# # Weight loading, rounding and splitting at start-up: column pieces for Wq and Wk, bias loads divided in two, new order of the preamble on SP, ACT and DVE

A Trainium2 kernel in raw Bass, reviewed for correctness before it was run.

## The reference

~~~python
import numpy as np
import jax
import jax.numpy as jnp
def _softmax(x, axis=-1):
    return jax.nn.softmax(x, axis=axis)
def _gelu(x):
    return jax.nn.gelu(x, approximate=True)
def _silu(x):
    return jax.nn.silu(x)
def _sigmoid(x):
    return jax.nn.sigmoid(x)
def _layernorm(x, axis=-1, eps=1e-05):
    m = jnp.mean(x, axis=axis, keepdims=True)
    v = jnp.var(x, axis=axis, keepdims=True)
    return (x - m) / jnp.sqrt(v + eps)
def _scatter_add(tgt, idx, src, axis=0):
    return tgt.at[idx].add(src)
def _segment_sum(src, seg, n):
    return jax.ops.segment_sum(src, seg, n)
kernel_name = 'mk_adj_resnorm_d1_adj_r2_d5b27e'
def setup_inputs(seed: int=0):
    np.random.seed(seed)
    _w = jnp.asarray
    def _rec_inputs():
        import jax
        import jax.numpy as jnp
        _gk = jax.random.key(seed)
        x = -0.0001538 + 1 * jax.random.normal(jax.random.fold_in(_gk, 1), (128, 128, 384), jnp.float32)
        _a = jax.random.bernoulli(jax.random.fold_in(_gk, 2), 0.03125, (128, 128, 128))
        _a = jnp.logical_or(_a, jnp.eye(128, dtype=bool))
        adj = _a
        return (x, adj)
    x, adj = _rec_inputs()
    def _L0_gnn_setup():
        import jax, jax.numpy as jnp
        import numpy as np
        B, S, H = (4, 1024, 384)
        NUM_HEADS = 6
        HEAD_SIZE = H // NUM_HEADS
        NEG = -9000000000000000.0
        def _heads(x):
            b, s, _ = x.shape
            return x.reshape(b, s, NUM_HEADS, HEAD_SIZE).transpose(0, 2, 1, 3)
        key = jax.random.key(seed)
        ks = jax.random.split(key, 10)
        seq_inputs = jax.random.normal(ks[0], (B, S, H), dtype=jnp.float32)
        gm = jax.random.randint(ks[1], (B, S, S), 0, 2) > 0
        graph_mask = gm | jnp.eye(S, dtype=bool)[None]
        sc = 1.0 / np.sqrt(H)
        Wq = jax.random.normal(ks[2], (H, H), dtype=jnp.float32) * sc
        bq = jnp.zeros((H,), dtype=jnp.float32)
        Wk = jax.random.normal(ks[3], (H, H), dtype=jnp.float32) * sc
        bk = jnp.zeros((H,), dtype=jnp.float32)
        Wv = jax.random.normal(ks[4], (H, H), dtype=jnp.float32) * sc
        bv = jnp.zeros((H,), dtype=jnp.float32)
        Wf = jax.random.normal(ks[5], (H, H), dtype=jnp.float32) * sc
        bf = jnp.zeros((H,), dtype=jnp.float32)
        return {'seq_inputs': seq_inputs, 'Wq': Wq, 'bq': bq, 'Wk': Wk, 'bk': bk, 'Wv': Wv, 'bv': bv, 'Wf': Wf, 'bf': bf, 'graph_mask': graph_mask}
    _L0_gnn_all = _L0_gnn_setup()
    _L0_gnn_in = {k: v for k, v in _L0_gnn_all.items() if k in ('Wq', 'bq', 'Wk', 'bk', 'Wv', 'bv', 'Wf', 'bf')}
    del _L0_gnn_all
    return {'x': x, 'adj': adj, 'L0_gnn_Wq': _L0_gnn_in['Wq'], 'L0_gnn_bq': _L0_gnn_in['bq'], 'L0_gnn_Wk': _L0_gnn_in['Wk'], 'L0_gnn_bk': _L0_gnn_in['bk'], 'L0_gnn_Wv': _L0_gnn_in['Wv'], 'L0_gnn_bv': _L0_gnn_in['bv'], 'L0_gnn_Wf': _L0_gnn_in['Wf'], 'L0_gnn_bf': _L0_gnn_in['bf']}
def reference(x, adj, L0_gnn_Wq, L0_gnn_bq, L0_gnn_Wk, L0_gnn_bk, L0_gnn_Wv, L0_gnn_bv, L0_gnn_Wf, L0_gnn_bf):
    import jax
    import jax.numpy as jnp
    def _L0_gnn_ref(seq_inputs, Wq, bq, Wk, bk, Wv, bv, Wf, bf, graph_mask):
        import jax, jax.numpy as jnp
        import numpy as np
        B, S, H = (4, 1024, 384)
        NUM_HEADS = 6
        HEAD_SIZE = H // NUM_HEADS
        NEG = -9000000000000000.0
        def _heads(x):
            b, s, _ = x.shape
            return x.reshape(b, s, NUM_HEADS, HEAD_SIZE).transpose(0, 2, 1, 3)
        q = _heads(seq_inputs @ Wq + bq)
        k = _heads(seq_inputs @ Wk + bk)
        v = _heads(seq_inputs @ Wv + bv)
        scores = jnp.einsum('bhqd,bhkd->bhqk', q, k) / np.sqrt(HEAD_SIZE)
        bias = jnp.where(graph_mask, 0.0, NEG)[:, None]
        probs = jax.nn.softmax(scores + bias, axis=-1)
        ctx = jnp.einsum('bhqk,bhkd->bhqd', probs, v)
        ctx = ctx.transpose(0, 2, 1, 3).reshape(seq_inputs.shape[0], seq_inputs.shape[1], H)
        return ctx @ Wf + bf
    x = _layernorm(x + _L0_gnn_ref(x, L0_gnn_Wq, L0_gnn_bq, L0_gnn_Wk, L0_gnn_bk, L0_gnn_Wv, L0_gnn_bv, L0_gnn_Wf, L0_gnn_bf, adj), axis=-1)
    return x
_drawn_inputs = setup_inputs
def setup_inputs(seed=0):
    import zlib
    import numpy as np
    out = dict(_drawn_inputs(seed))
    spreads = {'L0_gnn_bq': (0.0, 0.1),
     'L0_gnn_bk': (0.0, 0.1),
     'L0_gnn_bv': (0.0, 0.1),
     'L0_gnn_bf': (0.0, 0.1)}
    factors = {}
    for name, (base, spread) in spreads.items():
        noise = np.random.default_rng([zlib.crc32(name.encode()), seed]).standard_normal(out[name].shape)
        drawn = base * np.exp(spread * noise) if base else spread * noise
        out[name] = jnp.asarray(drawn.astype(out[name].dtype))
    for name, factor in factors.items():
        out[name] = (out[name] * factor).astype(out[name].dtype)
    return out
~~~

## The kernel before

This version passed the check below.

~~~python
from contextlib import ExitStack
import concourse.bass as bass
from concourse import mybir
ALU = mybir.AluOpType
ACT = mybir.ActivationFunctionType
AX = mybir.AxisListType
F32 = mybir.dt.float32
F32R = mybir.dt.float32r
U8 = mybir.dt.uint8
P = 128
BATCH = 128
SEQ = 128
HID = 384
HEADS = 6
HEAD = HID // HEADS
KC = HID // P
MATS = HEADS // 2
GROUP = 4
GTOK = GROUP * SEQ
GROUPS = BATCH // GROUP
PAIRS = BATCH // 2
TURN = 4
BANK = 512
BLK = 32
BLOCKS = SEQ // BLK
MASKED = -9000000000000000.0
LOWEST = -3.0e38
SCALE = 1.0 / HEAD ** 0.5
EPS = 1e-5
LAG = 2
AHEAD = 2
X_AHEAD = 4
BLOCKS_AHEAD = 6
X_LEAD = 3
STORE_LAG = 3
X_RING = 8
V_RING = 8
Y_RING = 4
PT_RING = 4
OUT_RING = 8
BY_MATMUL = 2 * GROUP
QK_JOBS = [("q", 0), ("k", 0), ("q", 1), ("k", 1), ("k", 2), ("q", 2)]
NJ = len(QK_JOBS)
HALF = NJ // 2
WARM_UPS = {-1: 8, 0: 7, 3: 12}
DMA = 16
def real(n, count):
    return not isinstance(n, int) or 0 <= n < count
def past(eng, sem, n, per=1):
    value = (n + 1) * per
    if isinstance(value, int) and value <= 0:
        return
    eng.wait_ge(sem, value)
def run_steps(eng, step, last, turns=PAIRS // TURN - 1):
    for p in range(-X_AHEAD, TURN):
        step(p // TURN, p % TURN)
    with eng.Fori(1, turns) as i:
        for c in range(TURN):
            step(i, c)
    for p in range(turns * TURN, last):
        step(p // TURN, p % TURN)
def attention_block(nc, x, adj, wq, bq, wk, bk, wv, bv, wf, bf, out):
    ctx = ExitStack()
    with ctx:
        def sb(name, shape, dt=F32):
            return ctx.enter_context(nc.sbuf_tensor(name, shape, dt))
        def sem(name):
            return ctx.enter_context(nc.semaphore(name))
        x_in = sb("x_in", [P, X_RING, HID])
        x_bias = sb("x_bias", [P, X_RING, HID])
        x_blocks = sb("x_blocks", [P, 2, KC, GROUP * BLOCKS, BLK])
        xT = sb("xT", [P, 2, KC, SEQ])
        xT_hi = sb("xT_hi", [P, 2, KC, GTOK], F32R)
        xT_lo = sb("xT_lo", [P, 2, KC, GTOK], F32R)
        w_hi = {m: sb(f"w{m}_hi", [P, KC, HID], F32R) for m in "qkvf"}
        w_lo = {m: sb(f"w{m}_lo", [P, KC, HID], F32R) for m in "qkvf"}
        qT = sb("qT", [P, 2, MATS, GTOK])
        kT = sb("kT", [P, 2, MATS, GTOK])
        v_sb = sb("v_sb", [P, V_RING, HID])
        adj_u8 = sb("adj_u8", [P, 2, GROUP, SEQ], U8)
        mask_bias = sb("mask_bias", [P, 2, SEQ])
        s_mask = sb("s_mask", [P, 2, HEADS, SEQ])
        probs = sb("probs", [P, 2, HEADS, SEQ])
        row_max = sb("row_max", [P, 2, HEADS])
        neg_max = sb("neg_max", [P, 2, HEADS])
        row_sum = sb("row_sum", [P, 2, HEADS])
        inv_sum = sb("inv_sum", [P, 2, HEADS])
        p_turned = sb("p_turned", [P, 2, BLOCKS, HEADS, BLK])
        pT = sb("pT", [P, PT_RING, BLOCKS, HEADS, BLK])
        p_out = nc.dram_tensor("p_out", (OUT_RING, P, HEADS * SEQ), F32).ap()
        cT_hi = sb("cT_hi", [P, 2, KC, SEQ], F32R)
        cT_lo = sb("cT_lo", [P, 2, KC, SEQ], F32R)
        y_sb = sb("y_sb", [P, Y_RING, HID])
        w_raw = {"q": y_sb[:, 0:KC, :]}
        for m, later in (("k", s_mask), ("v", probs), ("f", pT[:, :, :, :, :].rearrange("p n a h j -> p n a (h j)"))):
            w_raw[m] = later[:, :, :, :].rearrange("p a h k -> p (a h k)")[:, 0:KC * HID].rearrange(
                "p (c n) -> p c n", n=HID)
        stats = sb("stats", [P, 2, 6])
        mean_var = sb("mean_var", [P, 2, 2])
        var_eps = sb("var_eps", [P, 2, 1])
        rstd = sb("rstd", [P, 2, 1])
        minus_half = sb("minus_half", [P, 1])
        ident = sb("ident", [P, P])
        bq_col = sb("bq_col", [P, KC])
        bk_col = sb("bk_col", [P, KC])
        bv_col = sb("bv_col", [P, KC])
        bv_wide = p_turned[:, 0, 0:2, :, :].rearrange("p b h j -> p (b h j)").rearrange("p (c s) -> p c s", c=KC)
        bf_row = sb("bf_row", [P, HID])
        bias_row = sb("bias_row", [P, HID])
        def ps(name, banks):
            return ctx.enter_context(nc.psum_tensor(name, [P, banks * BANK], F32))
        scores_ps = ps("scores_ps", 4)
        qk_ps = [ps("qk_ps0", 1), ps("qk_ps1", 1)]
        cov_ps = [ps("cov_ps0", 1), ps("cov_ps1", 1)]
        def apart(eng):
            eng.nop(nofuse=True)
        def score_cols(e, h):
            first = (2 * e + h % 2) * BANK + h // 2 * SEQ
            return slice(first, first + SEQ)
        def tokens(n):
            return slice(n % GROUP * SEQ, (n % GROUP + 1) * SEQ)
        def chunks(ap):
            return ap[:, 0:HID].rearrange("p (c s) -> p c s", c=KC)
        def by_matmul(n):
            return isinstance(n, int) and n < BY_MATMUL
        def xT_bank(n):
            return scores_ps[:, n % 4 * BANK:(n % 4 + 1) * BANK]
        def xT_source(n, e):
            return chunks(xT_bank(n)) if by_matmul(n) else xT[:, e, :, :]
        x_loaded = [sem(f"x_loaded{n}") for n in range(X_RING)]
        x_blocks_loaded = [sem(f"x_blocks_loaded{n}") for n in range(2)]
        adj_loaded = [sem(f"adj_loaded{n}") for n in range(2)]
        y_stored = [sem(f"y_stored{n}") for n in range(Y_RING)]
        p_stored = [sem(f"p_stored{n}") for n in range(2)]
        pT_landed = [sem(f"pT_landed{n}") for n in range(PT_RING)]
        w_loaded = {m: sem(f"w{m}_loaded") for m in "qkvf"}
        biases_loaded = sem("biases_loaded")
        half_ready = sem("half_ready")
        ident_ready = sem("ident_ready")
        w_split = {m: sem(f"w{m}_split") for m in "qkvf"}
        w_hi_ready = {m: sem(f"w{m}_hi_ready") for m in "qkvf"}
        bv_widened = sem("bv_widened")
        bias_mm = sem("bias_mm")
        bias_row_ready = sem("bias_row_ready")
        scores_done = sem("scores_done")
        v_done = sem("v_done")
        out_done = sem("out_done")
        qk_done = sem("qk_done")
        ctx_done = sem("ctx_done")
        xT_done = sem("xT_done")
        cT_split = sem("cT_split")
        xT_split = sem("xT_split")
        x_turned = sem("x_turned")
        blocks_turned = sem("blocks_turned")
        max_found = sem("max_found")
        max_negated = sem("max_negated")
        sum_inverted = sem("sum_inverted")
        y_added = sem("y_added")
        y_stats = sem("y_stats")
        y_aggr = sem("y_aggr")
        var_ready = sem("var_ready")
        cT_hi_ready = sem("cT_hi_ready")
        xT_hi_ready = sem("xT_hi_ready")
        exp_done = sem("exp_done")
        v_copied = sem("v_copied")
        qk_copied = sem("qk_copied")
        masked_ready = sem("masked_ready")
        x_biased = sem("x_biased")
        probs_ready = sem("probs_ready")
        rstd_ready = sem("rstd_ready")
        y_ready = sem("y_ready")
        last_y_ready = sem("last_y_ready")
        def load_weight(eng, m, w):
            eng.dma_start(w_raw[m][:, :, :], w.rearrange("(c p) n -> p c n", p=P)).then_inc(w_loaded[m], DMA)
        def load_biases(eng):
            for dst, b in ((bq_col, bq), (bk_col, bk), (bv_col, bv)):
                eng.dma_start(dst[:, :], b.rearrange("(c p) -> p c", p=P), allow_slow_non_contiguous=True
                              ).then_inc(biases_loaded, DMA)
            eng.dma_start(bf_row[:, :], bf.rearrange("(a n) -> a n", a=1).broadcast_to([P, HID])
                          ).then_inc(biases_loaded, DMA)
        block = ctx.enter_context(nc.Block())
        @block.sync
        def _(sp):
            def load_x(n, slot):
                past(sp, x_biased, n - X_RING)
                if isinstance(n, int):
                    past(sp, xT_done, min(n - X_RING, BY_MATMUL - 1))
                sp.dma_start(x_in[:, slot, :], x[bass.ds(n, 1), :, :].rearrange("b p d -> p (b d)")
                             ).then_inc(x_loaded[slot], DMA)
            def load_x_blocks(i, c, half):
                g = 2 * i + (c + BLOCKS_AHEAD) // 2
                slot = (c + BLOCKS_AHEAD) // 2 % 2
                past(sp, x_turned, (g - 2) * GROUP + GROUP - 1 - BY_MATMUL)
                rows = x[bass.ds(g * GROUP, GROUP), :, :].rearrange("n (a j) d -> j (n a) d", j=BLK)
                for m in range(half * KC * BLOCKS // 2, (half + 1) * KC * BLOCKS // 2):
                    k, b = m // BLOCKS, m % BLOCKS
                    first = k * P + b * BLK
                    sp.dma_start(x_blocks[b * BLK:(b + 1) * BLK, slot, k, :, :],
                                 rows[:, :, first:first + BLK]).then_inc(x_blocks_loaded[slot], DMA)
            def store_blocks(c, e, n):
                past(sp, blocks_turned, n)
                sp.dma_start(p_out[(2 * c + e) % OUT_RING], p_turned[:, e, :, :, :].rearrange("p b h j -> p (b h j)")
                             ).then_inc(p_stored[e], DMA)
            def load_blocks(i, c, e, n):
                slot = (2 * c + e) % PT_RING
                past(sp, p_stored[e], TURN * i + c, per=DMA)
                for b in range(BLOCKS):
                    sp.dma_start(pT[b * BLK:(b + 1) * BLK, slot, :, :, :].rearrange("i a h j -> i a (h j)"),
                                 p_out[(2 * c + e) % OUT_RING].rearrange(
                                     "(a i) (b f) -> b i a f", a=BLOCKS, b=BLOCKS)[b]
                                 ).then_inc(pT_landed[slot], DMA)
            def step(i, c):
                p = TURN * i + c
                if isinstance(p, int) and p == -X_AHEAD:
                    for n in range(GROUP):
                        load_x(n, n)
                    load_weight(sp, "k", wk)
                    load_biases(sp)
                    sp.wait_ge(w_loaded["k"], DMA)
                    for n in range(GROUP, GROUP + 2):
                        load_x(n, n)
                    load_weight(sp, "v", wv)
                    for n in range(GROUP + 2, BY_MATMUL):
                        load_x(n, n)
                    load_weight(sp, "f", wf)
                if real(p + X_LEAD, PAIRS) and not by_matmul(2 * (p + X_LEAD)):
                    for e in range(2):
                        load_x(2 * (p + X_LEAD) + e, (2 * (c + X_LEAD) + e) % X_RING)
                if c % 2 == 0 and real(p + 2, PAIRS):
                    g, slot = 2 * i + c // 2 + 1, (c // 2 + 1) % 2
                    past(sp, masked_ready, 2 * (p - 1) + 1)
                    sp.dma_start(adj_u8[:, slot, :, :],
                                 adj[bass.ds(g * GROUP, GROUP), :, :].rearrange("b q k -> q b k")
                                 ).then_inc(adj_loaded[slot], DMA)
                if real(p - 1, PAIRS):
                    load_blocks(i, c - 1, 1, 2 * (p - 1) + 1)
                if real(p - STORE_LAG, PAIRS):
                    for e in range(2):
                        n = 2 * (p - STORE_LAG) + e
                        slot = (2 * (c - STORE_LAG) + e) % Y_RING
                        if isinstance(n, int) and n == BATCH - 1:
                            sp.wait_ge(last_y_ready, 1)
                        else:
                            past(sp, y_ready, n)
                        sp.dma_start(out[bass.ds(n, 1), :, :].rearrange("b p d -> p (b d)"), y_sb[:, slot, :]
                                     ).then_inc(y_stored[slot], DMA)
                if real(p, PAIRS):
                    store_blocks(c, 0, 2 * p)
                if real(p + BLOCKS_AHEAD, PAIRS) and not by_matmul(2 * (p + BLOCKS_AHEAD - c % 2)):
                    load_x_blocks(i, c, c % 2)
                if real(p, PAIRS):
                    load_blocks(i, c, 0, 2 * p)
                    store_blocks(c, 1, 2 * p + 1)
            run_steps(sp, step, PAIRS + STORE_LAG, PAIRS // TURN - 2)
            for slot in range(Y_RING):
                sp.wait_ge(y_stored[slot], DMA * (BATCH // Y_RING))
        @block.tensor
        def _(pe):
            def split_product(dst, pairs, done, n_chunks=KC):
                for k in range(n_chunks):
                    s_hi, s_lo, m_hi, m_lo = pairs(k)
                    nc.tensor.matmul(dst, s_hi, m_hi, start=k == 0, stop=False)
                    nc.tensor.matmul(dst, s_hi, m_lo, start=False, stop=False)
                    last = nc.tensor.matmul(dst, s_lo, m_hi, start=False, stop=k == n_chunks - 1)
                last.then_inc(done, 1)
            def scores(i, c, e, n):
                par = c // 2 % 2
                if e == 0:
                    past(pe, qk_copied, 2 * i + c // 2, per=NJ)
                    if isinstance(n, int) and n == 0:
                        past(pe, xT_split, BY_MATMUL - 1)
                        pe.wait_ge(bias_row_ready, 1)
                past(pe, max_found, n - 2)
                tok = tokens(2 * c + e)
                for h in range(HEADS):
                    rows = slice(h % 2 * HEAD, (h % 2 + 1) * HEAD)
                    last = nc.tensor.matmul(scores_ps[:, score_cols(e, h)], qT[rows, par, h // 2, tok],
                                            kT[rows, par, h // 2, tok], start=True, stop=True)
                last.then_inc(scores_done, 1)
            def ctx_product(i, c, p, e):
                n, at = 2 * (p - LAG) + e, 2 * (c - LAG) + e
                past(pe, pT_landed[at % PT_RING], 2 * i + at // PT_RING, per=BLOCKS * DMA)
                if isinstance(p, int) and p - 1 + AHEAD >= PAIRS:
                    past(pe, y_added, n - 2)
                else:
                    past(pe, v_copied, 2 * (p - 1 + AHEAD) + e)
                dst = cov_ps[e]
                for h in range(HEADS):
                    half = h % 2 * HEAD
                    last = nc.tensor.matmul(dst[half:half + HEAD, h // 2 * SEQ:(h // 2 + 1) * SEQ],
                                            v_sb[:, at % V_RING, h * HEAD:(h + 1) * HEAD],
                                            pT[:, at % PT_RING, :, h, :], start=True, stop=True)
                last.then_inc(ctx_done, 1)
            def qk_product(i, c, j):
                mat, m = QK_JOBS[j]
                g, par = 2 * i + (c + AHEAD) // 2, (c + AHEAD) // 2 % 2
                if isinstance(g, int) and g == 0:
                    past(pe, w_split[mat], m)
                past(pe, xT_split, g * GROUP + GROUP - 1)
                past(pe, qk_copied, g * NJ + j - 2)
                split_product(qk_ps[j % 2][:, :], lambda k: (
                    w_hi[mat][:, k, m * P:(m + 1) * P], w_lo[mat][:, k, m * P:(m + 1) * P],
                    xT_hi[:, par, k, :], xT_lo[:, par, k, :]), qk_done)
            def out_product(c, p, e):
                n = 2 * (p - LAG) + e
                if isinstance(p, int) and p == LAG:
                    past(pe, w_split["f"], KC - 1)
                past(pe, cT_split, n)
                split_product(cov_ps[e][:, 0:HID], lambda k: (
                    cT_hi[:, e, k, :], cT_lo[:, e, k, :], w_hi["f"][:, k, :], w_lo["f"][:, k, :]), out_done)
            def v_product(c, p, e):
                n, at = 2 * (p + AHEAD) + e, 2 * (c + AHEAD) + e
                par, tok = at // GROUP % 2, tokens(at)
                if isinstance(n, int) and n == 0:
                    past(pe, w_split["v"], KC - 1)
                past(pe, xT_split, n)
                if real(p - LAG, PAIRS):
                    past(pe, y_added, 2 * (p - LAG) + e)
                else:
                    past(pe, v_copied, n - 2)
                split_product(cov_ps[e][:, 0:HID], lambda k: (
                    xT_hi[:, par, k, tok], xT_lo[:, par, k, tok], w_hi["v"][:, k, :], w_lo["v"][:, k, :]), v_done)
            def transpose_x(n):
                past(pe, x_loaded[n % X_RING], 0, per=DMA)
                past(pe, xT_split, n - 4)
                for k in range(KC):
                    last = nc.tensor.transpose(xT_bank(n)[:, k * SEQ:(k + 1) * SEQ],
                                               x_in[:, n % X_RING, k * P:(k + 1) * P], ident[:, :])
                last.then_inc(xT_done, 1)
            def warm_up(n):
                for _ in range(n):
                    nc.tensor.transpose(qk_ps[1][:, 0:P], ident[:, :], ident[:, :])
            def bias_product():
                pe.wait_ge(w_loaded["f"], DMA)
                pe.wait_ge(bv_widened, 1)
                past(pe, xT_split, GROUP)
                for k in range(KC):
                    last = nc.tensor.matmul(xT_bank(0)[:, 0:HID], bv_wide[:, k, :], w_raw["f"][:, k, :],
                                            start=k == 0, stop=k == KC - 1)
                last.then_inc(bias_mm, 1)
            def step(i, c):
                p = TURN * i + c
                jobs = list(range(c % 2 * HALF, (c % 2 + 1) * HALF)) if real(p + AHEAD, PAIRS) else []
                if real(p, PAIRS):
                    for e in range(2):
                        scores(i, c, e, 2 * p + e)
                if real(p - LAG, PAIRS):
                    for e in range(2):
                        ctx_product(i, c, p, e)
                for j in jobs[:2]:
                    qk_product(i, c, j)
                if isinstance(p, int) and by_matmul(2 * (p + X_AHEAD)):
                    for e in range(2):
                        n = 2 * (p + X_AHEAD) + e
                        transpose_x(n)
                        if n in WARM_UPS:
                            warm_up(WARM_UPS[n])
                if isinstance(p, int) and p == -1:
                    bias_product()
                if real(p - LAG, PAIRS):
                    for e in range(2):
                        out_product(c, p, e)
                for j in jobs[2:]:
                    qk_product(i, c, j)
                if real(p + AHEAD, PAIRS):
                    for e in range(2):
                        v_product(c, p, e)
            pe.wait_ge(ident_ready, 2)
            warm_up(WARM_UPS[-1])
            run_steps(pe, step, PAIRS + LAG)
        @block.vector
        def _(dve):
            def split_weight(m):
                for k in range(KC):
                    cols = slice(k * P, (k + 1) * P)
                    past(dve, w_hi_ready[m], k)
                    nc.vector.tensor_tensor(w_lo[m][:, :, cols], w_raw[m][:, :, cols],
                                            w_hi[m][:, :, cols].bitcast(F32), ALU.subtract).then_inc(w_split[m], 1)
            def split_ctx(e, n):
                past(dve, cT_hi_ready, n)
                nc.vector.tensor_tensor(cT_lo[:, e, :, :], chunks(cov_ps[e]), cT_hi[:, e, :, :].bitcast(F32),
                                        ALU.subtract).then_inc(cT_split, 1)
            def turn_x(i, c, e, n):
                at = 2 * (c + X_AHEAD) + e
                par, b = at // GROUP % 2, at % GROUP
                past(dve, x_blocks_loaded[par], i + (at - BY_MATMUL) // (2 * GROUP), per=KC * BLOCKS * DMA)
                past(dve, xT_split, n - 2)
                nc.vector.transpose(xT[:, e, :, :].rearrange("p k (a j) -> p k a j", a=BLOCKS),
                                    x_blocks[:, par, :, b * BLOCKS:(b + 1) * BLOCKS, :]).then_inc(x_turned, 1)
            def split_x(c, e, n):
                at = 2 * (c + X_AHEAD) + e
                par, tok = at // GROUP % 2, tokens(at)
                past(dve, xT_hi_ready, n)
                nc.vector.tensor_tensor(xT_lo[:, par, :, tok], xT_source(n, e),
                                        xT_hi[:, par, :, tok].bitcast(F32), ALU.subtract).then_inc(xT_split, 1)
            def mask_and_max(e, n):
                past(dve, scores_done, n)
                past(dve, masked_ready, n)
                past(dve, exp_done, n - 2)
                apart(dve)
                for h in range(HEADS):
                    last = nc.vector.tensor_tensor_reduce(
                        out=s_mask[:, e, h, :], in0=scores_ps[:, score_cols(e, h)], in1=mask_bias[:, e, :],
                        scale=SCALE, scalar=LOWEST, op0=ALU.add, op1=ALU.max,
                        accum_out=row_max[:, e, h:h + 1])
                last.then_inc(max_found, 1)
                past(dve, max_found, n)
                nc.vector.tensor_scalar(neg_max[:, e, :], row_max[:, e, :], -1.0, None, ALU.mult
                                        ).then_inc(max_negated, 1)
            def turn_blocks(i, c, e, n):
                past(dve, probs_ready, n)
                past(dve, p_stored[e], TURN * i + c - 1, per=DMA)
                nc.vector.transpose(p_turned[:, e, :, :, :].rearrange("p b h j -> p h b j"),
                                    probs[:, e, :, :].rearrange("p h (b k) -> p h b k", b=BLOCKS)
                                    ).then_inc(blocks_turned, 1)
            def invert_sums(e, n):
                past(dve, exp_done, n)
                past(dve, probs_ready, n - 2)
                nc.vector.reciprocal(inv_sum[:, e, :], row_sum[:, e, :]).then_inc(sum_inverted, 1)
            def add_residual(i, c, e, n):
                at = 2 * (c - LAG) + e
                y = at % Y_RING
                past(dve, out_done, n)
                past(dve, x_biased, n)
                if isinstance(n, int):
                    if n >= Y_RING:
                        dve.wait_ge(y_stored[y], DMA * (n // Y_RING))
                else:
                    dve.wait_ge(y_stored[y], (2 * i + at // Y_RING) * DMA)
                nc.vector.tensor_tensor(y_sb[:, y, :], cov_ps[e][:, 0:HID], x_bias[:, at % X_RING, :], ALU.add
                                        ).then_inc(y_added, 1)
            def find_stats(c, e, n):
                y = (2 * (c - LAG) + e) % Y_RING
                past(dve, y_added, n)
                nc.vector.bn_stats(stats[:, e, :], y_sb[:, y, :]).then_inc(y_stats, 1)
                past(dve, y_stats, n)
                past(dve, y_ready, n - 2)
                apart(dve)
                nc.vector.bn_aggr(mean_var[:, e, :], stats[:, e, :]).then_inc(y_aggr, 1)
                past(dve, y_aggr, n)
                nc.vector.tensor_scalar(var_eps[:, e, :], mean_var[:, e, 1:2], EPS, None, ALU.add
                                        ).then_inc(var_ready, 1)
                if isinstance(n, int) and n == BATCH - 1:
                    past(dve, rstd_ready, n)
                    nc.vector.tensor_scalar(y_sb[:, y, :], y_sb[:, y, :], mean_var[:, e, 0:1],
                                            rstd[:, e, 0:1], ALU.subtract, ALU.mult).then_inc(last_y_ready, 1)
            def step(i, c):
                p = TURN * i + c
                early = isinstance(p, int) and p < 0
                if real(p, PAIRS):
                    for e in range(2):
                        mask_and_max(e, 2 * p + e)
                if real(p - LAG, PAIRS):
                    for e in range(2):
                        split_ctx(e, 2 * (p - LAG) + e)
                if early and p == -2:
                    split_weight("q")
                    split_weight("k")
                    dve.wait_ge(biases_loaded, 4 * DMA)
                    nc.vector.tensor_copy(bv_wide[:, :, :], bv_col[:, :].unsqueeze(2).broadcast_to([P, KC, P])
                                          ).then_inc(bv_widened, 1)
                if real(p + X_AHEAD, PAIRS) and not by_matmul(2 * (p + X_AHEAD)):
                    for e in range(2):
                        turn_x(i, c, e, 2 * (p + X_AHEAD) + e)
                if real(p, PAIRS):
                    invert_sums(0, 2 * p)
                    turn_blocks(i, c, 0, 2 * p)
                    invert_sums(1, 2 * p + 1)
                if real(p + X_AHEAD, PAIRS):
                    for e in range(2):
                        split_x(c, e, 2 * (p + X_AHEAD) + e)
                if early and p == -2:
                    split_weight("v")
                if early and p == -1:
                    dve.wait_ge(bias_mm, 1)
                    nc.vector.tensor_tensor(bias_row[:, :], xT_bank(0)[:, 0:HID], bf_row[:, :], ALU.add
                                            ).then_inc(bias_row_ready, 1)
                    split_weight("f")
                if real(p - LAG, PAIRS):
                    for e in range(2):
                        add_residual(i, c, e, 2 * (p - LAG) + e)
                    find_stats(c, 0, 2 * (p - LAG))
                if real(p, PAIRS):
                    turn_blocks(i, c, 1, 2 * p + 1)
                if real(p - LAG, PAIRS):
                    find_stats(c, 1, 2 * (p - LAG) + 1)
            run_steps(dve, step, PAIRS + LAG)
        @block.scalar
        def _(act):
            load_weight(act, "q", wq)
            def round_weight(m):
                act.wait_ge(w_loaded[m], DMA)
                for k in range(KC):
                    cols = slice(k * P, (k + 1) * P)
                    nc.scalar.copy(w_hi[m][:, :, cols], w_raw[m][:, :, cols]).then_inc(w_hi_ready[m], 1)
            def round_x(i, c, e, n):
                at = 2 * (c + X_AHEAD) + e
                par, tok = at // GROUP % 2, tokens(at)
                if by_matmul(n):
                    past(act, xT_done, n)
                else:
                    past(act, x_turned, n - BY_MATMUL)
                past(act, qk_done, 2 * i + at // GROUP - 2, per=NJ)
                past(act, v_done, n - 2 * GROUP)
                nc.scalar.copy(xT_hi[:, par, :, tok], xT_source(n, e)).then_inc(xT_hi_ready, 1)
            def round_ctx(e, n):
                past(act, ctx_done, n)
                past(act, out_done, n - 2)
                nc.scalar.copy(cT_hi[:, e, :, :], chunks(cov_ps[e])).then_inc(cT_hi_ready, 1)
            def exps(e, n):
                past(act, max_negated, n)
                past(act, blocks_turned, n - 2)
                for h in range(HEADS):
                    last = nc.scalar.activation(probs[:, e, h, :], s_mask[:, e, h, :], ACT.Exp,
                                                bias=neg_max[:, e, h:h + 1], scale=1.0,
                                                accum_out=row_sum[:, e, h:h + 1])
                last.then_inc(exp_done, 1)
            def copy_v(c, e, n):
                slot = (2 * (c + AHEAD) + e) % V_RING
                past(act, v_done, n)
                past(act, ctx_done, n - V_RING)
                nc.scalar.copy(v_sb[:, slot, :], cov_ps[e][:, 0:HID]).then_inc(v_copied, 1)
            def copy_qk(i, c, j):
                mat, m = QK_JOBS[j]
                g, par = 2 * i + (c + AHEAD) // 2, (c + AHEAD) // 2 % 2
                past(act, qk_done, g * NJ + j)
                past(act, scores_done, (g - 2) * GROUP + GROUP - 1)
                dst, col = (qT, bq_col) if mat == "q" else (kT, bk_col)
                nc.scalar.activation(dst[:, par, m, :], qk_ps[j % 2][:, :], ACT.Identity,
                                     bias=col[:, m:m + 1], scale=1.0).then_inc(qk_copied, 1)
            def step(i, c):
                p = TURN * i + c
                if isinstance(p, int) and p == -2:
                    round_weight("q")
                    round_weight("k")
                    act.wait_ge(biases_loaded, 4 * DMA)
                if real(p - LAG, PAIRS):
                    for e in range(2):
                        round_ctx(e, 2 * (p - LAG) + e)
                jobs = list(range(c % 2 * HALF, (c % 2 + 1) * HALF)) if real(p + AHEAD, PAIRS) else []
                for e in range(2):
                    if real(p, PAIRS):
                        exps(e, 2 * p + e)
                    for j in jobs[e:e + 1]:
                        copy_qk(i, c, j)
                if real(p + X_AHEAD, PAIRS):
                    for e in range(2):
                        round_x(i, c, e, 2 * (p + X_AHEAD) + e)
                for j in jobs[2:]:
                    copy_qk(i, c, j)
                if real(p + AHEAD, PAIRS):
                    for e in range(2):
                        copy_v(c, e, 2 * (p + AHEAD) + e)
            run_steps(act, step, PAIRS + LAG)
        @block.gpsimd
        def _(pool):
            nc.gpsimd.memset(minus_half[:, :], -0.5).then_inc(half_ready, 1)
            nc.gpsimd.memset(ident[:, :], 0.0).then_inc(ident_ready, 1)
            pool.wait_ge(ident_ready, 1)
            nc.gpsimd.affine_select(out=ident[:, :], in_=ident[:, :], compare_op=ALU.not_equal, fill=1.0,
                                    base=0, pattern=[[-1, P]], channel_multiplier=1).then_inc(ident_ready, 1)
            for m in "vf":
                pool.wait_ge(w_loaded[m], DMA)
                for k in range(KC):
                    cols = slice(k * P, (k + 1) * P)
                    nc.gpsimd.tensor_copy(w_hi[m][:, :, cols], w_raw[m][:, :, cols]).then_inc(w_hi_ready[m], 1)
            pool.wait_ge(half_ready, 1)
            def make_mask_bias(i, c, e, n):
                at = 2 * (c + 1) + e
                par = at // GROUP % 2
                past(pool, adj_loaded[par], i + at // (2 * GROUP), per=DMA)
                past(pool, max_found, n - 2)
                apart(pool)
                nc.gpsimd.tensor_scalar(mask_bias[:, e, :], adj_u8[:, par, at % GROUP, :], -MASKED / SCALE,
                                        MASKED / SCALE, ALU.mult, ALU.add).then_inc(masked_ready, 1)
            def add_bias(i, c, e, n):
                slot = (2 * c + e) % X_RING
                past(pool, x_loaded[slot], i, per=DMA)
                past(pool, y_added, n - X_RING)
                nc.gpsimd.tensor_tensor(x_bias[:, slot, :], x_in[:, slot, :], bias_row[:, :], ALU.add
                                        ).then_inc(x_biased, 1)
            def normalise_y(c, e, n):
                y = (2 * (c - LAG) + e) % Y_RING
                past(pool, var_ready, n)
                nc.gpsimd.tensor_tensor(rstd[:, e, :], var_eps[:, e, :], minus_half[:, :], ALU.pow
                                        ).then_inc(rstd_ready, 1)
                if isinstance(n, int) and n == BATCH - 1:
                    return
                past(pool, rstd_ready, n)
                apart(pool)
                nc.gpsimd.tensor_scalar(y_sb[:, y, :], y_sb[:, y, :], mean_var[:, e, 0:1], rstd[:, e, 0:1],
                                        ALU.subtract, ALU.mult).then_inc(y_ready, 1)
            def normalise_probs(e, n):
                past(pool, sum_inverted, n)
                nc.gpsimd.tensor_tensor(probs[:, e, :, :], probs[:, e, :, :],
                                        inv_sum[:, e, :].unsqueeze(2).broadcast_to([P, HEADS, SEQ]), ALU.mult
                                        ).then_inc(probs_ready, 1)
            def step(i, c):
                p = TURN * i + c
                if real(p + 1, PAIRS):
                    for e in range(2):
                        make_mask_bias(i, c, e, 2 * (p + 1) + e)
                if isinstance(p, int) and p == 0:
                    pool.wait_ge(bias_row_ready, 1)
                if real(p, PAIRS):
                    for e in range(2):
                        add_bias(i, c, e, 2 * p + e)
                    for e in range(2):
                        normalise_probs(e, 2 * p + e)
                if real(p - LAG, PAIRS):
                    for e in range(2):
                        normalise_y(c, e, 2 * (p - LAG) + e)
            run_steps(pool, step, PAIRS + LAG)
_INS = ["x", "adj", "L0_gnn_Wq", "L0_gnn_bq", "L0_gnn_Wk", "L0_gnn_bk", "L0_gnn_Wv", "L0_gnn_bv",
        "L0_gnn_Wf", "L0_gnn_bf"]
def kernel(**inputs):
    import numpy as _np
    import concourse.bacc as _bacc
    from concourse import mybir as _mybir
    from concourse.bass_utils import run_bass_kernel_spmd as _run
    nc = _bacc.Bacc("TRN2", target_bir_lowering=False, num_devices=1)
    arrays, args = {}, []
    for name in _INS:
        a = _np.ascontiguousarray(inputs[name])
        arrays[f"in_{name}"] = a
        args.append(nc.dram_tensor(f"in_{name}", a.shape, _mybir.dt.from_np(a.dtype), kind="ExternalInput").ap())
    out = nc.dram_tensor("out_0", (BATCH, SEQ, HID), F32, kind="ExternalOutput").ap()
    attention_block(nc, *args, out)
    r = _run(nc, [arrays], core_ids=[0])
    return r.results[0]["out_0"]
~~~

## The change

The change shortens the ramp before the first scores. Wq and Wk arrive as three 128-column pieces, each with its own semaphore, and each piece is rounded on the scalar engine and split on the vector engine just before the projection that uses it. The q/k bias columns come early under one semaphore, while the bv column and the bf row come later under another, because only the bias product and `bias_row` need them. Some waits whose target is always positive now call `wait_ge` directly instead of going through `past`.

~~~diff
--- before.py
+++ after.py
@@ -132,10 +132,12 @@
         adj_loaded = [sem(f"adj_loaded{n}") for n in range(2)]
         y_stored = [sem(f"y_stored{n}") for n in range(Y_RING)]
         p_stored = [sem(f"p_stored{n}") for n in range(2)]
         pT_landed = [sem(f"pT_landed{n}") for n in range(PT_RING)]
-        w_loaded = {m: sem(f"w{m}_loaded") for m in "qkvf"}
-        biases_loaded = sem("biases_loaded")
+        w_loaded = {m: sem(f"w{m}_loaded") for m in "vf"}
+        w_part_loaded = {m: [sem(f"w{m}_loaded{k}") for k in range(KC)] for m in "qk"}
+        qk_biases_loaded = sem("qk_biases_loaded")
+        vf_biases_loaded = sem("vf_biases_loaded")
         half_ready = sem("half_ready")
         ident_ready = sem("ident_ready")
         w_split = {m: sem(f"w{m}_split") for m in "qkvf"}
         w_hi_ready = {m: sem(f"w{m}_hi_ready") for m in "qkvf"}
@@ -171,14 +173,15 @@
         y_ready = sem("y_ready")
         last_y_ready = sem("last_y_ready")
         def load_weight(eng, m, w):
             eng.dma_start(w_raw[m][:, :, :], w.rearrange("(c p) n -> p c n", p=P)).then_inc(w_loaded[m], DMA)
-        def load_biases(eng):
-            for dst, b in ((bq_col, bq), (bk_col, bk), (bv_col, bv)):
-                eng.dma_start(dst[:, :], b.rearrange("(c p) -> p c", p=P), allow_slow_non_contiguous=True
-                              ).then_inc(biases_loaded, DMA)
-            eng.dma_start(bf_row[:, :], bf.rearrange("(a n) -> a n", a=1).broadcast_to([P, HID])
-                          ).then_inc(biases_loaded, DMA)
+        def load_weight_part(eng, m, w, k):
+            cols = slice(k * P, (k + 1) * P)
+            eng.dma_start(w_raw[m][:, :, cols], w[:, cols].rearrange("(c p) n -> p c n", p=P)
+                          ).then_inc(w_part_loaded[m][k], DMA)
+        def load_bias_column(eng, dst, b, loaded):
+            eng.dma_start(dst[:, :], b.rearrange("(c p) -> p c", p=P), allow_slow_non_contiguous=True
+                          ).then_inc(loaded, DMA)
         block = ctx.enter_context(nc.Block())
         @block.sync
         def _(sp):
             def load_x(n, slot):
@@ -213,16 +216,22 @@
                 p = TURN * i + c
                 if isinstance(p, int) and p == -X_AHEAD:
                     for n in range(GROUP):
                         load_x(n, n)
-                    load_weight(sp, "k", wk)
-                    load_biases(sp)
-                    sp.wait_ge(w_loaded["k"], DMA)
+                    load_bias_column(sp, bq_col, bq, qk_biases_loaded)
+                    load_bias_column(sp, bk_col, bk, qk_biases_loaded)
+                    load_weight_part(sp, "q", wq, 1)
+                    load_weight(sp, "v", wv)
                     for n in range(GROUP, GROUP + 2):
                         load_x(n, n)
-                    load_weight(sp, "v", wv)
+                    load_weight_part(sp, "k", wk, 1)
+                    load_weight_part(sp, "k", wk, 2)
+                    load_weight_part(sp, "q", wq, 2)
                     for n in range(GROUP + 2, BY_MATMUL):
                         load_x(n, n)
+                    load_bias_column(sp, bv_col, bv, vf_biases_loaded)
+                    sp.dma_start(bf_row[:, :], bf.rearrange("(a n) -> a n", a=1).broadcast_to([P, HID])
+                                 ).then_inc(vf_biases_loaded, DMA)
                     load_weight(sp, "f", wf)
                 if real(p + X_LEAD, PAIRS) and not by_matmul(2 * (p + X_LEAD)):
                     for e in range(2):
                         load_x(2 * (p + X_LEAD) + e, (2 * (c + X_LEAD) + e) % X_RING)
@@ -267,9 +276,9 @@
                 par = c // 2 % 2
                 if e == 0:
                     past(pe, qk_copied, 2 * i + c // 2, per=NJ)
                     if isinstance(n, int) and n == 0:
-                        past(pe, xT_split, BY_MATMUL - 1)
+                        pe.wait_ge(xT_split, BY_MATMUL)
                         pe.wait_ge(bias_row_ready, 1)
                 past(pe, max_found, n - 2)
                 tok = tokens(2 * c + e)
                 for h in range(HEADS):
@@ -294,26 +303,26 @@
             def qk_product(i, c, j):
                 mat, m = QK_JOBS[j]
                 g, par = 2 * i + (c + AHEAD) // 2, (c + AHEAD) // 2 % 2
                 if isinstance(g, int) and g == 0:
-                    past(pe, w_split[mat], m)
+                    pe.wait_ge(w_split[mat], m + 1)
                 past(pe, xT_split, g * GROUP + GROUP - 1)
                 past(pe, qk_copied, g * NJ + j - 2)
                 split_product(qk_ps[j % 2][:, :], lambda k: (
                     w_hi[mat][:, k, m * P:(m + 1) * P], w_lo[mat][:, k, m * P:(m + 1) * P],
                     xT_hi[:, par, k, :], xT_lo[:, par, k, :]), qk_done)
             def out_product(c, p, e):
                 n = 2 * (p - LAG) + e
                 if isinstance(p, int) and p == LAG:
-                    past(pe, w_split["f"], KC - 1)
-                past(pe, cT_split, n)
+                    pe.wait_ge(w_split["f"], KC)
+                pe.wait_ge(cT_split, n + 1)
                 split_product(cov_ps[e][:, 0:HID], lambda k: (
                     cT_hi[:, e, k, :], cT_lo[:, e, k, :], w_hi["f"][:, k, :], w_lo["f"][:, k, :]), out_done)
             def v_product(c, p, e):
                 n, at = 2 * (p + AHEAD) + e, 2 * (c + AHEAD) + e
                 par, tok = at // GROUP % 2, tokens(at)
                 if isinstance(n, int) and n == 0:
-                    past(pe, w_split["v"], KC - 1)
+                    pe.wait_ge(w_split["v"], KC)
                 past(pe, xT_split, n)
                 if real(p - LAG, PAIRS):
                     past(pe, y_added, 2 * (p - LAG) + e)
                 else:
@@ -332,9 +341,9 @@
                     nc.tensor.transpose(qk_ps[1][:, 0:P], ident[:, :], ident[:, :])
             def bias_product():
                 pe.wait_ge(w_loaded["f"], DMA)
                 pe.wait_ge(bv_widened, 1)
-                past(pe, xT_split, GROUP)
+                pe.wait_ge(xT_split, GROUP + 1)
                 for k in range(KC):
                     last = nc.tensor.matmul(xT_bank(0)[:, 0:HID], bv_wide[:, k, :], w_raw["f"][:, k, :],
                                             start=k == 0, stop=k == KC - 1)
                 last.then_inc(bias_mm, 1)
@@ -369,16 +378,15 @@
             warm_up(WARM_UPS[-1])
             run_steps(pe, step, PAIRS + LAG)
         @block.vector
         def _(dve):
-            def split_weight(m):
-                for k in range(KC):
-                    cols = slice(k * P, (k + 1) * P)
-                    past(dve, w_hi_ready[m], k)
-                    nc.vector.tensor_tensor(w_lo[m][:, :, cols], w_raw[m][:, :, cols],
-                                            w_hi[m][:, :, cols].bitcast(F32), ALU.subtract).then_inc(w_split[m], 1)
+            def split_weight(m, k):
+                cols = slice(k * P, (k + 1) * P)
+                dve.wait_ge(w_hi_ready[m], k + 1)
+                nc.vector.tensor_tensor(w_lo[m][:, :, cols], w_raw[m][:, :, cols],
+                                        w_hi[m][:, :, cols].bitcast(F32), ALU.subtract).then_inc(w_split[m], 1)
             def split_ctx(e, n):
-                past(dve, cT_hi_ready, n)
+                dve.wait_ge(cT_hi_ready, n + 1)
                 nc.vector.tensor_tensor(cT_lo[:, e, :, :], chunks(cov_ps[e]), cT_hi[:, e, :, :].bitcast(F32),
                                         ALU.subtract).then_inc(cT_split, 1)
             def turn_x(i, c, e, n):
                 at = 2 * (c + X_AHEAD) + e
@@ -440,9 +448,9 @@
                 past(dve, y_aggr, n)
                 nc.vector.tensor_scalar(var_eps[:, e, :], mean_var[:, e, 1:2], EPS, None, ALU.add
                                         ).then_inc(var_ready, 1)
                 if isinstance(n, int) and n == BATCH - 1:
-                    past(dve, rstd_ready, n)
+                    dve.wait_ge(rstd_ready, n + 1)
                     nc.vector.tensor_scalar(y_sb[:, y, :], y_sb[:, y, :], mean_var[:, e, 0:1],
                                             rstd[:, e, 0:1], ALU.subtract, ALU.mult).then_inc(last_y_ready, 1)
             def step(i, c):
                 p = TURN * i + c
@@ -453,13 +461,10 @@
                 if real(p - LAG, PAIRS):
                     for e in range(2):
                         split_ctx(e, 2 * (p - LAG) + e)
                 if early and p == -2:
-                    split_weight("q")
-                    split_weight("k")
-                    dve.wait_ge(biases_loaded, 4 * DMA)
-                    nc.vector.tensor_copy(bv_wide[:, :, :], bv_col[:, :].unsqueeze(2).broadcast_to([P, KC, P])
-                                          ).then_inc(bv_widened, 1)
+                    split_weight("k", 0)
+                    split_weight("q", 1)
                 if real(p + X_AHEAD, PAIRS) and not by_matmul(2 * (p + X_AHEAD)):
                     for e in range(2):
                         turn_x(i, c, e, 2 * (p + X_AHEAD) + e)
                 if real(p, PAIRS):
@@ -468,15 +473,25 @@
                     invert_sums(1, 2 * p + 1)
                 if real(p + X_AHEAD, PAIRS):
                     for e in range(2):
                         split_x(c, e, 2 * (p + X_AHEAD) + e)
+                        if early and p == -X_AHEAD and e == 0:
+                            split_weight("q", 0)
                 if early and p == -2:
-                    split_weight("v")
+                    for k in range(KC):
+                        split_weight("v", k)
+                    split_weight("k", 1)
+                    split_weight("k", 2)
+                    split_weight("q", 2)
+                    dve.wait_ge(vf_biases_loaded, 2 * DMA)
+                    nc.vector.tensor_copy(bv_wide[:, :, :], bv_col[:, :].unsqueeze(2).broadcast_to([P, KC, P])
+                                          ).then_inc(bv_widened, 1)
                 if early and p == -1:
                     dve.wait_ge(bias_mm, 1)
                     nc.vector.tensor_tensor(bias_row[:, :], xT_bank(0)[:, 0:HID], bf_row[:, :], ALU.add
                                             ).then_inc(bias_row_ready, 1)
-                    split_weight("f")
+                    for k in range(KC):
+                        split_weight("f", k)
                 if real(p - LAG, PAIRS):
                     for e in range(2):
                         add_residual(i, c, e, 2 * (p - LAG) + e)
                     find_stats(c, 0, 2 * (p - LAG))
@@ -486,14 +501,14 @@
                     find_stats(c, 1, 2 * (p - LAG) + 1)
             run_steps(dve, step, PAIRS + LAG)
         @block.scalar
         def _(act):
-            load_weight(act, "q", wq)
-            def round_weight(m):
-                act.wait_ge(w_loaded[m], DMA)
-                for k in range(KC):
-                    cols = slice(k * P, (k + 1) * P)
-                    nc.scalar.copy(w_hi[m][:, :, cols], w_raw[m][:, :, cols]).then_inc(w_hi_ready[m], 1)
+            load_weight_part(act, "q", wq, 0)
+            load_weight_part(act, "k", wk, 0)
+            def round_weight(m, k):
+                act.wait_ge(w_part_loaded[m][k], DMA)
+                cols = slice(k * P, (k + 1) * P)
+                nc.scalar.copy(w_hi[m][:, :, cols], w_raw[m][:, :, cols]).then_inc(w_hi_ready[m], 1)
             def round_x(i, c, e, n):
                 at = 2 * (c + X_AHEAD) + e
                 par, tok = at // GROUP % 2, tokens(at)
                 if by_matmul(n):
@@ -507,9 +522,9 @@
                 past(act, ctx_done, n)
                 past(act, out_done, n - 2)
                 nc.scalar.copy(cT_hi[:, e, :, :], chunks(cov_ps[e])).then_inc(cT_hi_ready, 1)
             def exps(e, n):
-                past(act, max_negated, n)
+                act.wait_ge(max_negated, n + 1)
                 past(act, blocks_turned, n - 2)
                 for h in range(HEADS):
                     last = nc.scalar.activation(probs[:, e, h, :], s_mask[:, e, h, :], ACT.Exp,
                                                 bias=neg_max[:, e, h:h + 1], scale=1.0,
@@ -529,12 +544,13 @@
                 nc.scalar.activation(dst[:, par, m, :], qk_ps[j % 2][:, :], ACT.Identity,
                                      bias=col[:, m:m + 1], scale=1.0).then_inc(qk_copied, 1)
             def step(i, c):
                 p = TURN * i + c
-                if isinstance(p, int) and p == -2:
-                    round_weight("q")
-                    round_weight("k")
-                    act.wait_ge(biases_loaded, 4 * DMA)
+                early = isinstance(p, int) and p < 0
+                if early and p == -2:
+                    round_weight("k", 0)
+                    round_weight("q", 1)
+                    act.wait_ge(qk_biases_loaded, 2 * DMA)
                 if real(p - LAG, PAIRS):
                     for e in range(2):
                         round_ctx(e, 2 * (p - LAG) + e)
                 jobs = list(range(c % 2 * HALF, (c % 2 + 1) * HALF)) if real(p + AHEAD, PAIRS) else []
@@ -545,10 +561,16 @@
                         copy_qk(i, c, j)
                 if real(p + X_AHEAD, PAIRS):
                     for e in range(2):
                         round_x(i, c, e, 2 * (p + X_AHEAD) + e)
+                        if early and p == -X_AHEAD and e == 0:
+                            round_weight("q", 0)
                 for j in jobs[2:]:
                     copy_qk(i, c, j)
+                if early and p == -2:
+                    round_weight("k", 1)
+                    round_weight("k", 2)
+                    round_weight("q", 2)
                 if real(p + AHEAD, PAIRS):
                     for e in range(2):
                         copy_v(c, e, 2 * (p + AHEAD) + e)
             run_steps(act, step, PAIRS + LAG)
@@ -580,19 +602,19 @@
                 nc.gpsimd.tensor_tensor(x_bias[:, slot, :], x_in[:, slot, :], bias_row[:, :], ALU.add
                                         ).then_inc(x_biased, 1)
             def normalise_y(c, e, n):
                 y = (2 * (c - LAG) + e) % Y_RING
-                past(pool, var_ready, n)
+                pool.wait_ge(var_ready, n + 1)
                 nc.gpsimd.tensor_tensor(rstd[:, e, :], var_eps[:, e, :], minus_half[:, :], ALU.pow
                                         ).then_inc(rstd_ready, 1)
                 if isinstance(n, int) and n == BATCH - 1:
                     return
-                past(pool, rstd_ready, n)
+                pool.wait_ge(rstd_ready, n + 1)
                 apart(pool)
                 nc.gpsimd.tensor_scalar(y_sb[:, y, :], y_sb[:, y, :], mean_var[:, e, 0:1], rstd[:, e, 0:1],
                                         ALU.subtract, ALU.mult).then_inc(y_ready, 1)
             def normalise_probs(e, n):
-                past(pool, sum_inverted, n)
+                pool.wait_ge(sum_inverted, n + 1)
                 nc.gpsimd.tensor_tensor(probs[:, e, :, :], probs[:, e, :, :],
                                         inv_sum[:, e, :].unsqueeze(2).broadcast_to([P, HEADS, SEQ]), ALU.mult
                                         ).then_inc(probs_ready, 1)
             def step(i, c):
~~~

## The check

The check is the build for the chip, then a run in the instruction-level simulator with its race detector on. The run must end, and the outputs must be finite and agree with the reference within bounds. The ways it can end:

A. it passes
B. a data race: two accesses to the same memory (SBUF, PSUM or DRAM) that nothing orders, a PSUM bank conflict among them
C. a semaphore race: a wait that different increments can meet, or an increment or clear that is not ordered with a wait and can change what the wait sees
D. deadlock or hang: instructions wait on each other for ever, whether the build finds the cycle, the simulator stops, or the run times out
E. NaN or inf turns up in an output or on the way
F. wrong values: finite, but they differ from the reference by more than the check allows
G. a read of memory that was never written or still holds another tile's data, or an access out of bounds
H. the build refuses the kernel: no space, an operand or instruction that the hardware rules do not allow, or a check of the builder such as low-precision accumulation
I. the chip stops the program with an error

## The review, before the run

**Order of pieces against counting semaphores.** This is the largest risk, since `w_hi_ready` and `w_split` count pieces and do not name them.
- ACT rounds q0 at p=-4, k0 and q1 at the start of p=-2, then k1, k2, q2 late in p=-2. Per matrix that is 0, 1, 2.
- DVE splits q0 at p=-4, k0 and q1 at p=-2, then v0..v2, k1, k2, q2. Again each matrix is in order, so `dve.wait_ge(w_hi_ready[m], k + 1)` means the right piece.
- PE runs q0, k0, q1 at p=-2 and k1, k2, q2 at p=-1 with `pe.wait_ge(w_split[mat], m + 1)`. The targets 1,1,2,2,3,3 match.

**Deadlock over the preamble.**
- PE transposes x0..x3 without waiting on any split. ACT does x0, q0, x1, x2, x3, and DVE follows in the same order.
- `qk_product(0)` needs `xT_split` 4 and `w_split["q"]` 1, both produced by p=-3. `k0` and `q1` need only ACT and DVE work at the head of p=-2.
- Transposes 4 and 5 need `xT_split` 1 and 2. ACT copies jobs 0 and 1, rounds x4 and x5, and copies job 2, which needs only q1.
- ACT then rounds k1, k2, q2 before `copy_v`. `v_product(0)` needs `w_split["v"]` 3, which depends on Pool and on DVE after x5, not on k1.
- At p=-1, jobs 3 and 4 need k1 and k2, which DVE finishes at p=-2. `bias_product` needs `bv_widened` and `xT_split` 5, both earlier on DVE. DVE waits for `bias_mm` after x7, whose transpose PE issues before the bias product. No cycle.
- SP lost its wait on the k weight. That wait only paced the queue; no buffer relied on it.

**DMA counts.** Each `w_part_loaded[m][k]` gets one DMA of 16 and a wait for 16. Six pieces are loaded: q0 and k0 from ACT, q1, k1, k2, q2 from SP. `qk_biases_loaded` and `vf_biases_loaded` each get two DMAs and a wait for the full 32, so no partial sum can satisfy the wait. About 73 semaphores are used, of the 256 on the core, of which some are reserved.

**Aliased buffers.**
- `w_raw["q"]` lies in `y_sb`, first overwritten by `add_residual` at p=2. DVE has by then waited for `w_hi_ready["q"]` 3, which covers the ACT reads and the three DMAs.
- `w_raw["k"]` lies in `s_mask`, overwritten by DVE at p=0 after its own k2 split. ACT's reads are covered in the same way.
- `w_raw["v"]` lies in `probs`. ACT's `exps` waits `max_negated`, which DVE raises after the v splits, and those waited for Pool.
- `w_raw["f"]` lies in `pT`. `load_blocks` still comes after `blocks_turned`, hence after the f splits and `bias_mm`.
- `bv_wide` in `p_turned` is overwritten at p=0, after DVE waited for `bias_mm`.

**Biases.** ACT reads `bq_col` and `bk_col` only after `qk_biases_loaded` 32. DVE reads `bv_col` and `bf_row` only after `vf_biases_loaded` 32. Nothing uninitialised is read.

**PSUM.** Owners and guards are unchanged. `bias_product` reuses bank 0 after x4 has been split (`GROUP + 1` = 5), and `scores` waits for `bias_row_ready`.

**Rewritten waits.** `past(e, s, n)` is `wait_ge(s, n + 1)` for n ≥ 0. `KC - 1`, `m`, `GROUP` and `BY_MATMUL - 1` became `KC`, `m + 1`, `GROUP + 1` and `BY_MATMUL`. In the loop n is non-negative, so no skipped wait becomes live.

**Shapes and numerics.** `w[:, cols].rearrange("(c p) n -> p c n", p=P)` is [128, 3, 128] with 512-byte runs and matches the destination. The arithmetic is the same as before. No use of the removed `biases_loaded`, `w_loaded["q"]` or `w_loaded["k"]` remains.

**Least trust.** The interleaved column pieces in `y_sb` and `s_mask`: one DMA may still be writing columns 128..255 of each row chunk while ACT reads 0..127. The bytes are disjoint, so this is safe with exact footprints. The earlier version already let ACT write one column piece of `w_hi` while DVE read another, and it passed.

Chances: A 93%, B 2%, C 1%, D 2%, E 0.3%, F 0.5%, G 0.5%, H 0.5%, I 0.2%.
Forecast: A.

## The result

The version passed the check. It also gave the right result on a Trainium2 chip.

## Why

The pass and the right result on the chip fit the reading of the code. No run with a part left out is shown, so the slips below are reasoned and not run.

**Order of pieces.** `w_hi_ready[m]` and `w_split[m]` count pieces without naming them, so where a wait asks for less than the full total, the engine that raises the count must take one matrix's pieces in the order that the wait assumes.
- ACT rounds q0 at p=-4, k0 and q1 at the head of p=-2, and k1, k2, q2 late in p=-2.
- DVE splits in the same order per matrix, under `dve.wait_ge(w_hi_ready[m], k + 1)`.
- PE uses q0, k0, q1 at p=-2 and k1, k2, q2 at p=-1, under `pe.wait_ge(w_split[mat], m + 1)`.

Had ACT rounded k2 before k1, the count of 2 would have released DVE onto the k1 columns of `w_hi`, not yet written.

**Progress through p=-2.** `round_weight("q", 1)` stands at the head of ACT's step. It comes before `for j in jobs[2:]`, where ACT waits for job 2. PE's job 2 waits for `w_split["q"]` to reach 2, and DVE's `split_weight("q", 1)` also stands at its head, so the chain ends at an ACT instruction already issued.

Moving that rounding down beside k1 would close a cycle. ACT would wait in `copy_qk` for job 2, PE before job 2 for the split, and DVE at its head for the rounding that ACT reaches only later.

The late pieces are safe for the same kind of reason. ACT rounds k1, k2, q2 before `copy_v`, whose `v_done` needs `w_split["v"]` at 3. DVE splits all of v, which Pool rounds, before it waits for k1.

**DMA completion.** Every q or k piece has its own semaphore, with one DMA and a wait for 16. Each bias semaphore gets two DMAs, and both waits ask for `2 * DMA`, the full total. One semaphore for all four biases with ACT's wait still at 32 could have been met by increments of other transfers.

**Staging memory used again.** The raw weights lie in buffers that serve the main loop.
- q lies in `y_sb`, first overwritten by `add_residual` at p=2. k lies in `s_mask`, overwritten by DVE at p=0. DVE has by then waited for all three roundings of both.
- v lies in `probs`. ACT overwrites it after `act.wait_ge(max_negated, n + 1)`, which DVE raises only after the v splits, and those waited for Pool.
- f lies in `pT`. The first `load_blocks` follows `blocks_turned` through `p_stored`, and DVE raised that after `dve.wait_ge(bias_mm, 1)` and the f splits.
- `bv_wide` lies in `p_turned`. The same `bias_mm` wait stands before the first `turn_blocks` on DVE.

Without that wait, the first `turn_blocks` would still follow PE's reads of `bv_wide`, through `scores_done` and PE's program order, but DVE's read of bank 0 for `bias_row` would have had no order against the bias product.

**The lost wait on SP.** `sp.wait_ge(w_loaded["k"], DMA)` guarded no destination: the loads behind it write other buffers. Its removal changes only when transfers are issued.

**Rewritten waits.** `past` with `per=1` is `wait_ge` on n + 1 and skips only non-positive integer targets. Each replaced call has n of at least 0, so the targets are unchanged.

**Not settled.** The runs do not show which of these waits would be missed if removed, nor whether the new order is faster.

## On a chip

A simulator pass leaves open the real arrival order of the many start-up transfers, but the kernel relies on none: it waits for the full count of every load semaphore, which the Trainium skill's page "DMA: Bandwidth & Descriptors" gives as the only value that means all data has landed. The version also gave the right result on a Trainium2 chip; how many runs that covers, and at what speed, is not shown.

## The review in hindsight

The forecast of A was right. The deciding step was the engine-by-engine trace of the preamble: "ACT copies jobs 0 and 1, rounds x4 and x5, and copies job 2, which needs only q1", together with the check that ACT, DVE and PE take each matrix's pieces in the order 0, 1, 2. That closed both the deadlock and the miscounted semaphore.

The list of aliased buffers was the other needed step, because moving the k1, k2 and q2 work later brings the last reads of the staging memory closer to its reuse.

One support was weaker than it looked. For a DMA writing some columns of a staging buffer while ACT reads others, the review leaned on the earlier version letting ACT write one piece of `w_hi` while DVE read another. That is two compute engines, not a DMA against an engine. The stronger ground, which the review also named, was the disjoint column slices in `load_weight_part` and `round_weight`; the pass agrees with it.

## What to carry to other kernels

When one load is cut into pieces under a counting semaphore, write down the order in which each engine produces and consumes the pieces and check that the orders agree per matrix. When start-up work is moved later, walk the engines side by side to see that no engine waits for a result whose inputs it issues further down, and list again every aliased staging buffer with its last reader and first overwriter. Where several DMAs in flight together share a semaphore, wait for their full total or give each its own.
